# A change to a kernel

A Trainium2 kernel in raw Bass. Each change is traced through the code before it is run; then its result is given, and at the end why.

## The inputs

From the reference program:

~~~python
kernel_name = 'mk_decoder_preln_d1_seqx_r2_042e71'
~~~

The reference program's inputs, by name, type and shape:

~~~text
x: float32 [2, 2048, 512]
ctx_1024: float32 [2, 77, 512]
mask_BxS2_bk0: bool [2, 77]
L0_attn_Wq: float32 [512, 512]
L0_attn_bq: float32 [512]
L0_attn_Wk: float32 [512, 512]
L0_attn_bk: float32 [512]
L0_attn_Wv: float32 [512, 512]
L0_attn_bv: float32 [512]
L0_xattn_Wq: float32 [512, 32]
L0_xattn_bq: float32 [32]
L0_xattn_Wk: float32 [512, 32]
L0_xattn_bk: float32 [32]
L0_xattn_Wv: float32 [512, 32]
L0_xattn_bv: float32 [32]
L0_xattn_Wout: float32 [512, 512]
L0_xattn_bout: float32 [512]
L0_ffn_Wg: float32 [8, 512]
L0_ffn_W1: float32 [8, 512, 2048]
L0_ffn_W2: float32 [8, 1024, 512]
~~~

## The kernel

This version passes the check below. Parts that the changes do not touch are left out, as marked.

~~~python
from contextlib import ExitStack
import concourse.bass as bass
from concourse import mybir
F32 = mybir.dt.float32
F32R = mybir.dt.float32r
BF16 = mybir.dt.bfloat16
U32 = mybir.dt.uint32
I32 = mybir.dt.int32
U8 = mybir.dt.uint8
ALU = mybir.AluOpType
ACT = mybir.ActivationFunctionType
AX = mybir.AxisListType
P = 128
D = 512
KC = D // P
NB, S = 2, 2048
N = NB * S
GT = 512
NG = S // GT
TI = GT // P
# ... lines 21 to 24 left out
CK, XH = 77, 32
PADW = 96
EX, TOPK, INNER = 8, 2, 1024
CAP = int(N * TOPK * 1.25 / EX)
ET = CAP // P
# ... lines 30 to 32 left out
STG = 4
CHUNKS = [4, 4, 2]
GROUPS = NB * NG
# ... lines 36 to 47 left out
SOON, SOON_TILES = GROUPS - 2, 2
SOON_SLOTS = SOON_TILES * P
# ... lines 50 to 52 left out
TABLE = TRASH + N * TOPK
# ... lines 54 to 56 left out
def late_until(g, place):
    return sum(len(jobs) for at, jobs in LATE_AT.items() if at <= (g, place))
def decoder(nc, x, wq, wk, wv, bq, bk, bv, ctxT, xwqT, xbq, xwk, xbk, xwv4, xbv4, wout, bout,
            mask, wg, w1, w2, out):
    x3d = nc.dram_tensor("x3_rows", (N + P, D), F32, kind="Internal").ap()
    table = nc.dram_tensor("slot_table", (TABLE, 2), U32, kind="Internal").ap()
    spill = nc.dram_tensor("late_xT", (2, 2, P, KC * GT), F32, kind="Internal").ap()
# ... lines 64 to 72 left out
    def keep(name, shape, dt=F32):
        return place(name, shape, dt, keep_at)
# ... lines 75 to 91 left out
    tok = keep("tok", [P, TI, TOPK])
    toki = keep("toki", [P, TI, TOPK], I32)
    trash = keep("trash", [P, TI, TOPK])
    trashi = keep("trashi", [P, TI, TOPK], I32)
# ... lines 96 to 112 left out
    topi = keep("topi", [P, TI, EX], U32)
    gd_raw = keep("gd_raw", [P, TI])
    gd = keep("gd", [P, TI])
    ge = keep("ge", [P, TI])
    gs = keep("gs", [P, TI])
    gate = keep("gate", [P, TI, TOPK])
    ef = keep("ef", [P, TI, TOPK])
    oh = keep("oh", [P, TI, TOPK, EX])
    hot = keep("hot", [P, TI, EX], BF16)
    pos = keep("pos", [P, TI, EX])
    ohp = keep("ohp", [P, TI, TOPK, EX])
# ... lines 124 to 134 stand in the diff
    need_i = keep("need_i", [1, EX])
    zero8 = keep("zero8", [1, EX])
    metaf = keep("metaf", [1, 4, EX + 1])
    meta = keep("meta", [1, 4, EX + 1], U32)
    offs = keep("offs", [P, TI, TOPK])
    efs = keep("efs", [P, TI, TOPK])
    unused = keep("unused", [P, 1])
    used_soon = keep("used_soon", [P, 1])
    etab_soon = keep("etab_soon", [P, SOON_TILES, 2], U32)
    etab_next = keep("etab_next", [P, ET, 2], U32)
    etab = keep("etab", [P, len(CHUNKS) * TI, 2], U32)
    tabinit = keep("tabinit", [P, (EX + 1) * ET + SOON_TILES, 2], I32)
# ... lines 147 to 152 left out
    for q in range(2):
        slot_at.append(front_at[0])
        xT.append((fr(f"xT{q}_hi", [P, KC, GT], F32R), fr(f"xT{q}_lo", [P, KC, GT], F32R)))
    q_at = front_at[0]
    qT = [fr(f"qT{g}", [P, KC, GT]) for g in range(EARLY)]
# ... lines 158 to 174 left out
    zrow = fr("zrow", [P, D])
# ... lines 176 to 182 left out
    def alias(name, shape, dt, at):
        return place(name, shape, dt, [at])
# ... lines 185 to 187 left out
    xT2 = alias("xT2", [P, KC, GT], F32, one_at + 8192 * 6)
# ... lines 189 to 218 left out
    stage = [ff(f"stage{i}", [P, 1024]) for i in range(STG)]
    w2_hi = ff("w2_hi", [P, FJ, D], F32R)
    w2_lo = ff("w2_lo", [P, FJ, D], F32R)
    hg_hi = ff("hg_hi", [P, FJ, GT], F32R)
    hg_lo = ff("hg_lo", [P, FJ, GT], F32R)
    xe_hi = ff("xe_hi", [P, KC, GT], F32R)
    xe_lo = ff("xe_lo", [P, KC, GT], F32R)
    xg = ff("xg", [P, TI, D])
    gl = [ff(f"gl{i}", [P, GT]) for i in range(2)]
    hp = [ff(f"hp{i}", [P, GT]) for i in range(2)]
    ost = [ff(f"ost{i}", [P, D]) for i in range(4)]
    assert base + ffn_at[0] <= nc.sbuf_usable_end, ffn_at
    with ExitStack() as ctx:
        pg = ctx.enter_context(nc.psum_tensor("pg", [P, 4, 512], F32))
        pt = [ctx.enter_context(nc.psum_tensor(f"pt{i}", [P, 512], F32)) for i in range(2)]
        pj = [ctx.enter_context(nc.psum_tensor(f"pj{i}", [P, 512], F32)) for i in range(2)]
        def sem(name):
            return ctx.enter_context(nc.semaphore(name))
# ... lines 237 to 301 left out
        s_x2t = sem("x2_tile_ready")
        s_neg3 = sem("x2_means_ready")
        s_rstd3 = sem("x2_rstd_ready")
        s_xn3 = sem("xn3_ready")
        s_lg = sem("logits_ready")
        s_gd = sem("gate_diff_ready")
        s_ge = sem("gate_exp_ready")
        s_hot = sem("onehot_ready")
# ... lines 310 to 318 stand in the diff
        s_wst = [sem(f"w_piece_loaded{i}") for i in range(STG)]
        s_w_hi = sem("w_hi_ready")
        s_w_lo = sem("w_lo_ready")
        s_etab = sem("expert_table_loaded")
        s_etc = sem("expert_table_copied")
        s_xg0 = [sem(f"first_rows_gathered{i}") for i in range(CHUNKS[0])]
        s_xg = sem("rows_gathered")
        s_xet = sem("xe_psum_ready")
        s_xehi = sem("xe_hi_ready")
        s_xelo = sem("xe_lo_ready")
        s_h = sem("h_psum_ready")
        s_gl = sem("gelu_ready")
        s_hp = sem("gelu_gate_ready")
        s_hghi = sem("hg_hi_ready")
        s_hglo = sem("hg_lo_ready")
        s_y = sem("expert_out_psum_ready")
        s_yev = sem("expert_out_scaled")
        s_add = sem("rows_added")
# ... lines 337 to 343 stand in the diff
        def wait_alone(engine, semaphore, value):
            if not isinstance(value, int):
                engine.to_reg(value)
            engine.wait_ge(s_const, 2)
            engine.wait_ge(semaphore, value)
        def rows_ready(engine, s):
            if s:
                engine.wait_ge(s_xn, s)
# ... lines 352 to 354 left out
        def _(sp):
# ... lines 356 to 376 left out
            sp.dma_start(table_t, tabinit[:].bitcast(U32)).then_inc(s_init, 16)
# ... lines 378 to 398 left out
            def dst(s):
                t = stage[s % STG]
                return t[:] if s < W1P else t[:].rearrange("p (f n) -> p f n", f=2)
            def first_pieces(pieces):
                for s in pieces:
                    if s >= STG:
                        sp.wait_ge(s_w_lo, s - STG + 1)
                    sp.dma_start(dst(s), piece(0, s)).then_inc(s_wst[s % STG], 16)
            for g in range(GROUPS):
                if g == GROUPS - 2:
# ... lines 409 to 415 stand in the diff
                if g == SOON:
                    first_pieces(range(STG, STG + 2))
                if g == GROUPS - 1:
                    first_pieces(range(STG + 2, STG + 6))
                for q in range(2):
                    if g == RELOAD_AT[q]:
                        sp.wait_ge(s_proj, JA + (q + 1) * KC)
                        sp.wait_ge(s_spill, 64)
                        for half in range(2):
                            sp.dma_start(xT[q][half][:].bitcast(F32).rearrange("p k t -> p (k t)"), spill[q, half]
                                         ).then_inc(s_reload[q], 16)
                sp.wait_ge(s_xn3, (g + 1) * TI)
                sp.dma_start(x3_g[g], xn3[:]).then_inc(s_x3, 16)
                if g + 4 < GROUPS:
# ... lines 430 to 441 stand in the diff
                        sp.wait_ge(s_etc, e)
                        sp.dma_start(etab_next[:], table_t[:, bass.ds(e * ET + SOON_TILES, ET)]).then_inc(s_etab, 16)
                    sp.wait_ge(s_w_lo, e * WP + s - STG + 1)
                    if s < W1P:
                        src = w1[bass.ds(e, 1), s].rearrange("o p n -> (o p) n")
                    else:
                        src = w2[bass.ds(e, 1)].rearrange("o (q f p) n -> (o q) p f n",
                                                          q=W2P, p=P)[s - W1P]
                    sp.dma_start(dst(s), src).then_inc(s_wst[s % STG], 16)
            sp.wait_ge(s_etc, EX)
            sp.dma_start(etab_next[:], table_t[:, EX * ET + SOON_TILES:(EX + 1) * ET + SOON_TILES]).then_inc(s_etab, 16)
            tiles = sp.value_load(meta[0:1, 1, EX:EX + 1], min_val=0, max_val=EX * ET + SOON_TILES)
            wait_alone(sp, s_add, 16 + 16 * tiles)
        @block.gpsimd
        def _(pool):
# ... lines 457 to 462 left out
            def inverse_std(q):
                step(p.tensor_scalar(var_e[q][:], mv[q][:, :, 1], LN_EPS, None, ALU.add))
                return p.tensor_tensor(rstd[q][:], var_e[q][:], half_neg[:], ALU.pow)
            def inverse_std_of(q, squares):
                step(p.tensor_scalar(var_e[q][:], squares[:], 1.0 / D, LN_EPS, ALU.mult, ALU.add))
                return p.tensor_tensor(rstd[q][:], var_e[q][:], half_neg[:], ALU.pow)
            def rstd_in(s):
# ... lines 470 to 474 left out
                p.tensor_scalar(neg_mean[0][:], mv[0][:, :, 0], -1.0, None, ALU.mult)
                step(inverse_std(0))
                p.tensor_tensor(shift[0][:], neg_mean[0][:], rstd[0][:], ALU.mult).then_inc(s_rstd, 1)
# ... lines 478 to 481 left out
            p.memset(zrow[:], 0.0)
# ... lines 483 to 485 left out
            step(p.iota(tabinit[:, :, 0], pattern=[[0, (EX + 1) * ET + SOON_TILES]], base=N, channel_multiplier=1))
# ... lines 487 to 496 left out
            p.memset(metaf[:, 1, 0:1], float(SOON_TILES))
            p.memset(metaf[:, 2, 0:1], 1.0)
            p.iota(iota8i[:], pattern=[[1, EX]], base=0, channel_multiplier=0)
            p.iota(toki[:], pattern=[[P, TI], [0, TOPK]], base=0, channel_multiplier=1)
            p.iota(trashi[:], pattern=[[TOPK * P, TI], [P, TOPK]], base=TRASH,
                   channel_multiplier=1).then_inc(s_const, 1)
            pool.wait_ge(s_const, 2)
            p.dma_start(out[N:N + P, :], zrow[:]).then_inc(s_add, 16)
            def k_sums(s, tiles):
                for i in tiles:
# ... lines 507 to 511 left out
                    else:
                        pool.wait_ge(s_ks, s * TI + i)
                        ins = p.tensor_tensor(k_sum[:], k_sum[:], kf[i % 2][:], ALU.add)
                    ins.then_inc(s_ks, 1)
            for s in range(GROUPS):
                if s == 0:
                    k_sums(s, range(2))
                if s + 1 < GROUPS:
                    rstd_in(s + 1)
# ... lines 521 to 527 stand in the diff
                    if s == 0:
                        pool.wait_ge(s_o, TI)
                    p.tensor_tensor(qT[s // KC][:, s % KC, :], fe[s % 2][:], frl[s % 2][:],
                                    ALU.add).then_inc(s_fmq, 1)
            def rstd_1(g):
                pool.wait_ge(s_sq, max(8 * g, TI))
                inverse_std_of(0, sq1).then_inc(s_rstd1, 1)
            def sigma(g):
                pool.wait_ge(s_s2, g + 1)
                step(p.tensor_scalar(sig[:, 0], mv2[:, :, 1], CK / (CK - 1.0), None, ALU.mult))
                p.tensor_tensor(sig[:, 1], sig[:, 0], half_pos[:], ALU.pow).then_inc(s_sig, 1)
            def norm3(g):
                pool.wait_ge(s_sq, min(8 * g + 12, 8 * GROUPS))
                if g:
                    pool.wait_ge(s_xn3, g * TI)
                step(inverse_std_of(1, sq3))
                p.tensor_tensor(shift[1][:], neg3[:], rstd[1][:], ALU.mult).then_inc(s_rstd3, 1)
# ... lines 545 to 555 stand in the diff
                for i in range(SOON_TILES):
                    p.indirect_dma_start(
                        out=xg[:, i, :], out_offset=None, in_=x3d,
                        in_offset=bass.IndirectOffsetOnAxis(ap=etab_soon[:, i, 0:1], axis=0)).then_inc(s_xg, 16)
            def add_soon():
                for i in range(SOON_TILES):
                    pool.wait_ge(s_yev, i + 2)
                    pool.wait_ge(s_add, 16 + 16 * i)
# ... lines 564 to 579 stand in the diff
            for g in range(GROUPS):
                if g >= 1:
                    scatter(g - 1, range(0, TI * TOPK // 2 - 1))
                    late_q(late(g - 1, 1))
                    scatter(g - 1, range(TI * TOPK // 2 - 1, TI * TOPK - 2))
                late_q(late(g - 1, 2))
                if g + 1 < GROUPS:
                    if g >= 1:
                        scatter(g - 1, range(TI * TOPK - 2, TI * TOPK))
                    rstd_1(g + 1)
# ... lines 590 to 602 stand in the diff
                        out=xg[:, i, :], out_offset=None, in_=x3d,
                        in_offset=bass.IndirectOffsetOnAxis(ap=src_tab[:, t0 + i, 0:1], axis=0)
                    ).then_inc(s_xg, 16)
            pool.wait_ge(s_meta, 1)
            pool.wait_ge(s_etab, 32)
            pool.wait_ge(s_x3, 16 * GROUPS)
            pool.wait_ge(s_xet, SOON_TILES)
            for i in range(CHUNKS[0]):
# ... lines 611 to 617 stand in the diff
                pool.wait_ge(s_xg0[i], 16)
            pool.wait_ge(s_etab, 48)
            with pool.Fori(0, EX) as e:
                count = pool.value_load(meta[0:1, 0, bass.ds(e, 1)], min_val=0, max_val=CAP)
                tb = pool.value_load(meta[0:1, 1, bass.ds(e, 1)], min_val=SOON_TILES, max_val=EX * ET + SOON_TILES)
                tb_next = pool.value_load(meta[0:1, 1, bass.ds(e + 1, 1)], min_val=SOON_TILES, max_val=EX * ET + SOON_TILES)
                wait_alone(pool, s_add, 16 + 16 * tb)
                p.tensor_copy(etab[:, 0:ET], etab_next[:]).then_inc(s_etc, 1)
                wait_alone(pool, s_etc, e + 1)
                def ahead(c, tiles, from_next):
                    wait_alone(pool, s_xet, tb + 4 * c + CHUNKS[c])
                    if from_next:
                        wait_alone(pool, s_etab, 16 * (e + 4))
                        gather(etab_next, 0, tiles)
                    else:
                        gather(etab, 4 * (c + 1), tiles)
                def add_rows(c):
                    for i in range(CHUNKS[c]):
                        t = 4 * c + i
                        wait_alone(pool, s_yev, tb + t + 2)
                        wait_alone(pool, s_add, 16 + 16 * (tb + t))
                        p.indirect_dma_start(
                            out=out, out_offset=bass.IndirectOffsetOnAxis(ap=etab[:, t, 0:1], axis=0),
                            in_=ost[i][:], in_offset=None, compute_op=ALU.add).then_inc(s_add, 16)
                with pool.If(count > 4 * P):
                    ahead(0, CHUNKS[1], False)
                    add_rows(0)
                    with pool.If(count > 8 * P):
                        ahead(1, CHUNKS[2], False)
                        add_rows(1)
                        ahead(2, CHUNKS[0], True)
                        add_rows(2)
                    with pool.Else():
                        ahead(1, CHUNKS[0], True)
                        add_rows(1)
                with pool.Else():
                    ahead(0, CHUNKS[0], True)
# ... lines 655 to 657 left out
        def _(act):
# ... lines 659 to 735 left out
            def turned_rows(to, tiles, bank):
                for i in tiles:
                    turned(to[:, :, i * P:(i + 1) * P], (bank + i) % 2)
            def late_q(jobs):
                for s in jobs:
# ... lines 741 to 745 left out
                    i, c = s % 2, slice(s % KC, s % KC + 1)
# ... lines 747 to 753 left out
            def squares(g, pair, means, negative, to):
                act.wait_ge(means, 2 * g + pair + 1)
                for i in range(2 * pair, 2 * pair + 2):
# ... lines 757 to 760 left out
                    a.activation(junk[i % 2][:], xr[g % 4][:, i, :], ACT.Square, bias=negative[:, i:i + 1],
                                 accum_out=to[:, i:i + 1]).then_inc(s_sq, 1)
# ... lines 763 to 780 left out
            def gate_exp(g):
                act.wait_ge(s_gd, g + 1)
                a.activation(ge[:], gd[:], ACT.Exp).then_inc(s_ge, 1)
# ... lines 784 to 786 left out
            def split(e, s):
                act.wait_ge(s_wst[s % STG], e * (16 * WP // STG) + 16 * (s // STG + 1))
                a.activation(w_dst(s), stage[s % STG][:], ACT.Copy).then_inc(s_w_hi, 1)
# ... lines 790 to 802 left out
            for g in range(GROUPS):
# ... lines 804 to 809 left out
                    turned_rows(xT2, range(2), 1)
                    late_q(late(g, 0))
                    squares_1(g + 1, 1)
                    turned_rows(xT2, range(2, TI), 1)
                if g == GROUPS - 1:
                    rows_hi(0, range(SOON_TILES))
                    for s in range(2, STG):
                        split(0, s)
                squares_3(g)
# ... lines 819 to 826 stand in the diff
                if j < FJ:
                    act.wait_ge(s_h, j + 1)
                    if j >= 2:
                        act.wait_ge(s_hp, j - 1)
                    a.activation(gl[j % 2][:, 0:SOON_SLOTS], pg[:, j % 2, 0:SOON_SLOTS], ACT.Gelu).then_inc(s_gl, 1)
                if j >= 1:
                    act.wait_ge(s_hp, j)
                    a.activation(soon_hi[:, j - 1, :], hp[(j - 1) % 2][:, 0:SOON_SLOTS], ACT.Copy).then_inc(s_hghi, 1)
                if j == 0:
                    split(0, STG)
                if j == 1:
                    split(0, STG + 1)
                    split(0, STG + 2)
                if j == 2:
                    normalise3(GROUPS - 1)
                if j == 3:
                    split(0, STG + 3)
                if j == 4:
# ... lines 845 to 851 stand in the diff
                rows_hi(SOON_TILES, range(2 * i, 2 * i + 2))
            act.wait_ge(s_meta, 1)
            with act.Fori(0, EX) as e:
                count = act.value_load(meta[0:1, 0, bass.ds(e, 1)], min_val=0, max_val=CAP)
                tb = act.value_load(meta[0:1, 1, bass.ds(e, 1)], min_val=SOON_TILES, max_val=EX * ET + SOON_TILES)
                ib = act.value_load(meta[0:1, 2, bass.ds(e, 1)], min_val=1, max_val=EX * 3 + 1)
                three_chunks = act.value_load(meta[0:1, 3, bass.ds(e, 1)], min_val=0, max_val=1)
                with act.Fori(0, len(CHUNKS)) as c:
                    left = act.snap(count - c * (4 * P), min_val=-8 * P, max_val=CAP)
                    first = act.snap(tb + c * 4, min_val=SOON_TILES, max_val=EX * ET + 10)
                    next_is_full = act.snap(three_chunks * (c % 2) < 1, min_val=0, max_val=1)
                    following = act.snap(first + 2 + (c < 2) * 2, min_val=2, max_val=EX * ET + 14)
# ... lines 864 to 866 left out
                    def out_scaled(i):
# ... lines 868 to 871 left out
                        a.activation(ost[i][:], pj[i % 2][:], ACT.Copy,
                                     scale=etab[:, bass.ds(c * 4 + i, 1), 1:2].rearrange("p o w -> p (o w)").bitcast(F32)
# ... lines 874 to 879 left out
                    with act.If(left > 0):
                        for j in range(FJ + 1):
# ... lines 882 to 891 left out
                            if j < 2:
                                with act.If(own_weights > 0):
                                    act.wait_ge(s_y, first + 1)
                                    for s in range(W1P + 2 * j, W1P + 2 * j + 2):
                                        split(e, s)
                            if j >= 1:
                                with act.If(weights_next > 0):
                                    split(e + 1, j - 1)
# ... lines 900 to 908 left out
        def _(pe):
# ... lines 910 to 950 left out
            def xattn_scores():
                pe.wait_ge(s_xev, 1)
                for m in range(KC):
                    to = pt[1][:, m * NB * CK:(m + 1) * NB * CK] if m < 3 else pt[0][:, 0:NB * CK]
                    mm(to, xwqT_sb[:, m * P:(m + 1) * P], kT[:], start=True, stop=True)
# ... lines 956 to 977 left out
            def project(s):
                x_hi, x_lo = xT[s % 2]
                for j in range(JOBS[s]):
# ... lines 981 to 1002 left out
                    if j < TI:
                        tk = slice(j * P, (j + 1) * P)
# ... lines 1005 to 1011 left out
                    else:
                        q_job(o, slice((j - TI) * P, (j - TI + 1) * P), x_hi, x_lo)
            def gram(s, tiles):
                if s % NG == 0 and tiles[0] == 0 and s:
                    pe.wait_ge(s_gev, 2 * (s // NG))
                for i in tiles:
                    pe.wait_ge(s_xnlo, s * TI + i + 1)
                    pe.wait_ge(s_klo, s * TI + i + 1)
                    for c in range(KC):
                        m = slice(c * P, (c + 1) * P)
# ... lines 1022 to 1028 left out
            def keys_values(b):
# ... lines 1030 to 1034 left out
                for m in range(KC):
                    cols = slice(m * P, (m + 1) * P)
# ... lines 1037 to 1056 left out
            def late_q(g, place):
                for s in late(g, place):
# ... lines 1059 to 1068 left out
                    q_job(pj[BANK[s]][:], slice(s % KC * P, (s % KC + 1) * P), *xT[s // KC % 2])
# ... lines 1070 to 1096 left out
            def turn_x1(g, tiles):
                at = {}
                for i in tiles:
                    pe.wait_ge(s_x1, g * TI + i + 1)
                    to = bank((1 + i) % 2)
                    for k in range(KC):
                        ins = nc.tensor.transpose(to[:, k * P:(k + 1) * P], xr[g % 4][:, i, k * P:(k + 1) * P],
                                                  ident[:])
                    ins.then_inc(s_bt, 1)
                    at[i] = nt[0]
                return at
            def scores(g, at):
# ... lines 1109 to 1111 left out
                for i in range(TI):
                    pe.wait_ge(s_btev, at[i])
# ... lines 1114 to 1117 left out
            def turn_exp(g):
                pe.wait_ge(s_e, g + 1)
                to = bank(0)
                for i in range(TI):
                    ins = nc.tensor.transpose(to[0:CK, i * P:(i + 1) * P], sc[:, i, :], ident[:])
                ins.then_inc(s_bt, 1)
                return nt[0]
            def sums(g, at):
                b = g // NG
                pe.wait_ge(s_btev, at)
# ... lines 1128 to 1150 left out
            def turn_soon():
                pe.wait_ge(s_xg, 16 * SOON_TILES)
                for i in range(SOON_TILES):
# ... lines 1154 to 1193 left out
            def turn_first_rows(tiles):
                for i in tiles:
                    pe.wait_ge(s_xg0[i], 16)
                    if i >= 2:
                        pe.wait_ge(s_xelo, SOON_TILES + i - 1)
# ... lines 1199 to 1201 left out
            pe.wait_ge(s_xelo, SOON_TILES)
            for j in range(FJ):
# ... lines 1204 to 1208 left out
                for half in range(2):
                    m = slice(half * P, (half + 1) * P)
# ... lines 1211 to 1218 left out
            for i in range(SOON_TILES):
                m = slice(i * P, (i + 1) * P)
# ... lines 1221 to 1227 left out
                if i == 0:
                    pe.wait_ge(s_meta, 1)
                    for r, value in ((at_e, 0), (at_c, 0), (at_first, SOON_TILES), (at_done, FJ)):
# ... lines 1231 to 1233 left out
            with pe.Fori(0, EX * len(CHUNKS)):
                with pe.If(pe.snap(at_e, min_val=0, max_val=EX) < EX):
# ... lines 1236 to 1238 left out
                    first = pe.snap(at_first, min_val=SOON_TILES, max_val=EX * ET + SOON_TILES)
                    done = pe.snap(at_done, min_val=FJ, max_val=(EX * 3 + 1) * FJ)
                    following = pe.snap(first + 2 + (c < 2) * 2, min_val=2, max_val=EX * ET + 14)
                    def up(tiles):
                        w = tiles * P
                        pe.wait_ge(s_xelo, following)
                        for j in range(FJ):
# ... lines 1246 to 1248 left out
                            for half in range(2):
                                m = slice(half * P, (half + 1) * P)
# ... lines 1251 to 1262 left out
                    def out_tile(i):
                        m = slice(i * P, (i + 1) * P)
# ... lines 1265 to 1284 left out
                    gathered = pe.snap((first + (c < 2) * 2) * 16 + next_is_full * 32, min_val=32,
                                       max_val=16 * (EX * ET + 18))
# ... lines 1287 to 1290 left out
                    pe.reg_load(at_next, meta[0:1, 0, bass.ds(e + 1, 1)])
# ... lines 1292 to 1310 left out
        def _(dve):
# ... lines 1312 to 1318 left out
            def link(ins):
                links[0] += 1
                ins.then_inc(s_dve, 1)
                dve.wait_ge(s_dve, links[0])
# ... lines 1323 to 1332 left out
            def normalise_first():
                dve.wait_ge(s_rstd, 1)
                for i in range(TI):
                    v.tensor_scalar(xn[:, i, :], x_in[:, i, :], mv[0][:, i, 0:1], rstd[0][:, i:i + 1],
                                    ALU.subtract, ALU.mult).then_inc(s_xn0, 1)
            def key_bias(s, j):
# ... lines 1339 to 1342 left out
                v.tensor_tensor(kb[j % 2][:], pj[j % 2][:], bk_all[:], ALU.add).then_inc(s_kb, 1)
# ... lines 1344 to 1352 left out
            def job(s, j):
# ... lines 1354 to 1361 left out
                v.scalar_tensor_tensor(dst, fe[j % 2][:], 1.0, frl[j % 2][:], ALU.min, ALU.add
# ... lines 1363 to 1376 left out
            def xattn_inputs():
                dve.wait_ge(s_const, 2)
                v.tensor_copy(iota8[:], iota8i[:]).then_inc(s_hglo, 1)
                v.tensor_copy(tok[:], toki[:])
                v.tensor_copy(trash[:], trashi[:])
                dve.wait_ge(s_xattn_in, 16 * XATTN_LOADS)
                dve.wait_ge(s_wout_in, 16 * WOUT_LOADS)
                v.tensor_scalar(maskc[:], mask_sb[:], -1e-32, None, ALU.mult)
                v.tensor_copy(bq_b[:], xbq_sb[:].broadcast_to([XH, P]))
                link(v.tensor_reduce(xwq_sum[:], xwqT_sb[:], AX.X, ALU.add))
                link(v.tensor_scalar(xwq_sum[:], xwq_sum[:], 1.0 / D, None, ALU.mult))
                v.tensor_scalar(xwqT_sb[:], xwqT_sb[:], xwq_sum[:], None, ALU.subtract)
            def xattn_keys_out():
                dve.wait_ge(s_xset, 1)
                v.tensor_scalar(kT[:], pt[0][0:XH, 0:NB * CK], xbk_sb[:], float(D) ** -0.5, ALU.add, ALU.mult)
                v.tensor_scalar(vT[:], pt[0][:, 256:256 + NB * CK], xbv_sb[:], None, ALU.add)
                for k in range(KC):
                    ins = v.scalar_tensor_tensor(wgp[:, k, :], pt[1][:, 0:EX], -1.0 / D, wg_sb[:, k, :],
                                                 ALU.mult, ALU.add)
# ... lines 1396 to 1417 left out
            def next_stats(s):
                dve.wait_ge(s_xin, 16 * s)
                dve.wait_ge(s_rstd, s)
                link(stats(x_in, 0, range(TI)))
# ... lines 1422 to 1425 left out
            link(ins)
# ... lines 1427 to 1443 left out
            for s in range(GROUPS):
# ... lines 1445 to 1448 left out
                if s == 0:
# ... lines 1450 to 1452 left out
                    v.tensor_scalar(bq_neg[:], bq_c[:], -1.0, None, ALU.mult)
# ... lines 1454 to 1459 left out
                for j in range(JOBS[s] + 2):
# ... lines 1461 to 1470 left out
                    if j == 0 and ahead:
                        link(stats(x_in, 0, range(2, TI)))
# ... lines 1473 to 1488 left out
            def attention_out(g, pair):
# ... lines 1490 to 1495 left out
                for q in range(2):
                    dve.wait_ge(s_o, g * TI + 2 * pair + q + 1)
                    ins = v.tensor_scalar(den[:, q], pg[:, 2 * q:2 * q + 2, HD:HD + 3 * HW + 1:HW],
                                          Z_EPS, None, ALU.add)
                link(ins)
                for q in range(2):
                    ins = v.reciprocal(zz[:, q], den[:, q])
                link(ins)
                for q in range(2):
                    v.tensor_tensor(
                        kf[q][:].rearrange("p (a h c) -> p a h c", a=2, h=4),
                        pg[:, 2 * q:2 * q + 2, 0:4 * HW].rearrange("p a (h w) -> p a h w", w=HW)[:, :, :, 0:HD],
                        zz[:, q].unsqueeze(3).broadcast_to([P, 2, 4, HD]), ALU.mult).then_inc(s_oev, 1)
                dve.wait_ge(s_oev, g * TI + 2 * pair + 2)
                for q in range(2):
                    i = 2 * pair + q
                    v.scalar_tensor_tensor(x1[:, i, :], kf[q][:], 1.0, x1[:, i, :], ALU.mult, ALU.add,
                                           accum_out=sum1[:, i:i + 1]).then_inc(s_x1, 1)
                dve.wait_ge(s_x1, g * TI + 2 * pair + 2)
                two = slice(2 * pair, 2 * pair + 2)
                v.tensor_scalar(neg1[:, two], sum1[:, two], -1.0 / D, None, ALU.mult).then_inc(s_neg1, 1)
            def score_stats(g):
                dve.wait_ge(s_rstd1, g + 1)
                dve.wait_ge(s_s, g + 1)
                for i in range(TI):
                    ins = v.scalar_tensor_tensor(sc[:, i, :], pj[0][:, i * PADW:i * PADW + CK], rstd[0][:, i:i + 1],
                                                 sbias[:, g // NG, :], ALU.mult, ALU.add)
# ... lines 1523 to 1528 left out
                link(ins)
# ... lines 1530 to 1532 left out
            def softmax(g):
                dve.wait_ge(s_sig, g + 1)
                link(v.tensor_scalar(sig[:, 2], sig[:, 1], SIG_EPS, None, ALU.add))
                link(v.reciprocal(sig[:, 3], sig[:, 2]))
                v.scalar_tensor_tensor(nbias[:], mv2[:, :, 0], -1.0, sig[:, 3], ALU.mult, ALU.mult).then_inc(s_ex, 1)
            def logits(g):
# ... lines 1539 to 1543 left out
                link(v.tensor_tensor(lgs[:], lgs[:], sinv[:].unsqueeze(2).broadcast_to([P, TI, EX]), ALU.mult))
                v.tensor_tensor(lg[:], lgs[:], lgx[g % 2][:], ALU.add).then_inc(s_lg, 1)
            def route(g):
# ... lines 1547 to 1549 left out
                link(ins)
                for i in range(TI):
                    ins = v.max_index(topi[:, i, :], top[:, i, :], lg[:, i, :])
                link(v.tensor_tensor(gd_raw[:], top[:, :, 1], top[:, :, 0], ALU.subtract))
                link(v.tensor_copy(ef[:], topi[:, :, 0:TOPK]))
                link(v.tensor_tensor(oh[:].rearrange("p i k e -> p (i k) e"),
                                     ef[:].rearrange("p i k -> p (i k)").unsqueeze(2).broadcast_to([P, TI * TOPK, EX]),
                                     iota8[:].unsqueeze(1).broadcast_to([P, TI * TOPK, EX]), ALU.is_equal))
                v.tensor_tensor(hot[:], oh[:, :, 0, :], oh[:, :, 1, :], ALU.add).then_inc(s_hot, 1)
                link(v.tensor_scalar(offs[:], ef[:], 0.5, float(SOON_SLOTS) if g < SOON else used_soon[:, 0:1],
                                     ALU.is_gt, ALU.mult))
                link(v.scalar_tensor_tensor(efs[:], ef[:], float(CAP), offs[:], ALU.mult, ALU.add))
            def cross_out(g):
                x2 = xr[g % 4]
                for i in range(TI):
                    dve.wait_ge(s_x2p, g * TI + i + 1)
                    v.scalar_tensor_tensor(x2[:, i, :], pg[:, i, :], sinv[:, i:i + 1], x2[:, i, :],
                                           ALU.mult, ALU.add, accum_out=sum3[:, i:i + 1]).then_inc(s_x2t, 1)
                    if i % 2:
                        two = slice(i - 1, i + 1)
                        dve.wait_ge(s_x2t, g * TI + i + 1)
                        v.tensor_scalar(neg3[:, two], sum3[:, two], -1.0 / D, None, ALU.mult).then_inc(s_neg3, 1)
            def gate_diff(g):
                dve.wait_ge(s_rstd3, g + 1)
                v.tensor_tensor(gd[:], gd_raw[:], rstd[1][:], ALU.mult).then_inc(s_gd, 1)
            def positions_out(g):
                dve.wait_ge(s_pos, g + 1)
                link(v.tensor_tensor(pos[:], pj[1][:, 0:TI * EX].rearrange("p (i e) -> p i e", e=EX),
                                     carry[:].unsqueeze(1).broadcast_to([P, TI, EX]), ALU.add))
                v.tensor_tensor(carry[:], pj[1][:, TI * EX:(TI + 1) * EX], carry[:], ALU.add).then_inc(s_posev, 1)
            def gates(g):
                dve.wait_ge(s_ge, g + 1)
                link(v.tensor_scalar(gs[:], ge[:], 1.0, None, ALU.add))
                link(v.reciprocal(gate[:, :, 0], gs[:]))
                link(v.tensor_tensor(gate[:, :, 1], ge[:], gate[:, :, 0], ALU.mult))
            def slots(g):
                dve.wait_ge(s_posev, g + 1)
                link(v.tensor_tensor(ohp[:], oh[:], pos[:].unsqueeze(2).broadcast_to([P, TI, TOPK, EX]), ALU.mult))
                link(v.tensor_reduce(pe_[:], ohp[:], AX.X, ALU.add))
                v.scalar_tensor_tensor(slot[:], pe_[:], 0.0 if g < SOON else unused[:, 0:1], efs[:], ALU.add, ALU.add)
                link(v.tensor_scalar(kept[:], pe_[:], float(CAP), None, ALU.is_lt))
                link(v.tensor_tensor(slot[:], slot[:], trash[:], ALU.subtract))
                link(v.tensor_tensor(slot[:], slot[:], kept[:], ALU.mult))
                if g == SOON - 1:
                    link(v.tensor_scalar(unused[:], carry[:, 0:1], -1.0, float(SOON_SLOTS), ALU.mult, ALU.add))
# ... lines 1595 to 1614 stand in the diff
                for i in tiles:
                    dve.wait_ge(s_xehi, first + i + 1)
                    low(xe_lo[:, :, i * P:(i + 1) * P], pt[i % 2][:].rearrange("p (k t) -> p k t", k=KC),
                        xe_hi[:, :, i * P:(i + 1) * P]).then_inc(s_xelo, 1)
            def w_parts(s):
                if s < W1P:
                    return [t[:, s].rearrange("p k n -> p (k n)") for t in (w1_lo, w1_hi)]
                return [t[:, 2 * (s - W1P):2 * (s - W1P) + 2].rearrange("p f n -> p (f n)") for t in (w2_lo, w2_hi)]
            def split(e, s):
                dve.wait_ge(s_w_hi, e * WP + s + 1)
                lo, hi = w_parts(s)
                low(lo, stage[s % STG][:], hi).then_inc(s_w_lo, 1)
# ... lines 1627 to 1632 left out
            for g in range(GROUPS):
# ... lines 1634 to 1636 left out
                else:
                    for s in range(2):
                        split(0, s)
# ... lines 1640 to 1643 left out
                if more_groups:
                    cross_out(g)
                    positions_out(g)
                    score_stats(g + 1)
                    slots(g)
                    gate_diff(g)
                    softmax(g + 1)
                    gates(g)
                    pack_tokens(g)
                else:
                    cross_out(g)
# ... lines 1655 to 1663 stand in the diff
                step(v.tensor_scalar(cnt[:, 0:1], cnt[:, 0:1], used_soon[0:1, 0:1], 1.0, ALU.subtract, ALU.max))
                v.tensor_copy(metaf[:, 0, 0:EX], cnt[:])
                v.tensor_scalar(more[:, 0, :], cnt[:], float(CHUNKS[0] * P), None, ALU.is_gt)
                step(v.tensor_scalar(more[:, 1, :], cnt[:], float((CHUNKS[0] + CHUNKS[1]) * P), None, ALU.is_gt))
                v.scalar_tensor_tensor(need_i[:], more[:, 0, :], 1.0, more[:, 1, :], ALU.add, ALU.add)
                step(v.tensor_scalar(need_t[:], more[:, 0, :], float(CHUNKS[1]), float(CHUNKS[0]), ALU.mult, ALU.add))
                step(v.scalar_tensor_tensor(need_t[:], more[:, 1, :], float(CHUNKS[2]), need_t[:], ALU.mult, ALU.add))
                v.tensor_tensor_scan(metaf[:, 1, 1:EX + 1], need_t[:], zero8[:], float(SOON_TILES), ALU.add, ALU.add)
                step(v.tensor_tensor_scan(metaf[:, 2, 1:EX + 1], need_i[:], zero8[:], 1.0, ALU.add, ALU.add))
                step(v.tensor_copy(metaf[:, 3, 0:EX], more[:, 1, :]))
                v.tensor_copy(meta[:], metaf[:]).then_inc(s_meta, 1)
            for j in range(FJ + 1):
                if j < FJ:
                    dve.wait_ge(s_gl, j + 1)
                    dve.wait_ge(s_hglo, max(j, 1))
                    v.tensor_tensor(hp[j % 2][:, 0:SOON_SLOTS], gl[j % 2][:, 0:SOON_SLOTS],
                                    pg[:, 2 + j % 2, 0:SOON_SLOTS], ALU.mult).then_inc(s_hp, 1)
                if j >= 1:
                    dve.wait_ge(s_hghi, j)
                    dve.wait_ge(s_hp, j)
                    low(soon_lo[:, j - 1, :], hp[(j - 1) % 2][:, 0:SOON_SLOTS], soon_hi[:, j - 1, :]).then_inc(s_hglo, 1)
                if j == 4:
                    dve.wait_ge(s_out, 16 * (GROUPS - 1))
                if j < FJ:
# ... lines 1688 to 1697 stand in the diff
                count = dve.value_load(meta[0:1, 0, bass.ds(e, 1)], min_val=0, max_val=CAP)
                tb = dve.value_load(meta[0:1, 1, bass.ds(e, 1)], min_val=SOON_TILES, max_val=EX * ET + SOON_TILES)
                ib = dve.value_load(meta[0:1, 2, bass.ds(e, 1)], min_val=1, max_val=EX * 3 + 1)
                three_chunks = dve.value_load(meta[0:1, 3, bass.ds(e, 1)], min_val=0, max_val=1)
                with dve.Fori(0, len(CHUNKS)) as c:
                    left = dve.snap(count - c * (4 * P), min_val=-8 * P, max_val=CAP)
                    next_is_full = dve.snap(three_chunks * (c % 2) < 1, min_val=0, max_val=1)
                    following = dve.snap(tb + c * 4 + 2 + (c < 2) * 2, min_val=2, max_val=EX * ET + 14)
                    done = dve.snap((ib + c) * FJ, min_val=FJ, max_val=(EX * 3 + 3) * FJ)
# ... lines 1707 to 1713 left out
                    with dve.If(left > 0):
                        for j in range(FJ + 1):
                            if j < FJ:
                                dve.wait_ge(s_gl, done + (j + 1))
                                dve.wait_ge(s_hglo, done + max(j, 1))
                                v.tensor_tensor(hp[j % 2][:], gl[j % 2][:], pg[:, 2 + j % 2, :],
                                                ALU.mult).then_inc(s_hp, 1)
# ... lines 1721 to 1724 left out
                            if j < 2:
                                with dve.If(own_weights > 0):
                                    for s in range(W1P + 2 * j, W1P + 2 * j + 2):
                                        split(e, s)
                            if j >= 1:
                                with dve.If(weights_next > 0):
                                    split(e + 1, j - 1)
# ... lines 1732 to 1734 left out
def kernel(x, ctx_1024, mask_BxS2_bk0, L0_attn_Wq, L0_attn_bq, L0_attn_Wk, L0_attn_bk, L0_attn_Wv,
# ... lines 1736 to 1742 left out
    arrays = {
        "x": a(x).reshape(N, D),
# ... lines 1745 to 1762 left out
    args["out"] = nc.dram_tensor("out_rows", (N + P, D), F32, kind="ExternalOutput").ap()
    decoder(nc, **args)
    r = run_bass_kernel_spmd(nc, [arrays], core_ids=[0])
    return r.results[0]["out_rows"][:N].reshape(NB, S, D)
~~~

## The check

Each version is built for the chip and then run in the instruction-level simulator with its race detector on. The run must end, and the outputs must be finite and agree with the reference within bounds. A version can fail by a data race, a semaphore race, a deadlock, NaN or inf, wrong values, a read of memory that it has not written, or a refusal by the build. The simulator fills memory that was never written with NaN and refuses most reads of bytes that still belong to an earlier tile.

## Change 1, to the kernel above

~~~diff
--- before.py
+++ after.py
@@ -124,11 +124,8 @@
     pe_ = keep("pe_", [P, TI, TOPK])
     kept = keep("kept", [P, TI, TOPK])
     slot = keep("slot", [P, TI, TOPK])
-    dest = keep("dest", [P, TI * TOPK], U32)
-    dest_tok = keep("dest_tok", [P, TI * TOPK], U32)
-    pack_last = keep("pack_last", [P, TI * TOPK, 2], U32)
-    dest_gate = keep("dest_gate", [P, TI * TOPK], U32)
-    pack = keep("pack", [P, TI * TOPK, 2], U32)
+    dest = [keep(f"dest{b}", [P, TI * TOPK], U32) for b in range(2)]
+    pack = [keep(f"pack{b}", [P, TI * TOPK, 2], U32) for b in range(2)]
     cnt = keep("cnt", [1, EX])
     more = keep("more", [1, 2, EX])
     need_t = keep("need_t", [1, EX])
@@ -310,9 +307,8 @@
         s_pos = sem("positions_psum_ready")
         s_posev = sem("positions_copied")
         s_dest = sem("slots_ready")
-        s_scat = sem("slots_written")
-        s_gates = sem("last_gates_ready")
-        s_gscat = sem("last_gates_written")
+        s_scat = [sem(f"slots_written{b}") for b in range(2)]
+        s_zero = sem("spare_rows_zeroed")
         s_out = sem("x2_stored")
         s_x3 = sem("x3_stored")
         s_meta = sem("meta_ready")
@@ -337,7 +333,6 @@
         x_g = x.rearrange("(g i p) d -> g p i d", g=GROUPS, i=TI, p=P)
         out_g = out[0:N, :].rearrange("(g i p) d -> g p i d", g=GROUPS, i=TI, p=P)
         x3_g = x3d[0:N, :].rearrange("(g i p) d -> g p i d", g=GROUPS, i=TI, p=P)
-        table_words = table.rearrange("t (w o) -> (t w) o", o=1)
         table_t = table[0:TRASH, :].rearrange("(t p) w -> p t w", p=P)
         XATTN_LOADS, WOUT_LOADS, WQ_LOADS, WV_LOADS = 7, 5, 2, 2
         block = ctx.enter_context(nc.Block())
@@ -409,7 +404,8 @@
                     sp.wait_ge(s_o, GROUPS * TI)
                     first_pieces(range(STG))
                 if g == SOON:
-                    sp.wait_ge(s_scat, 16 + 16 * TI * TOPK * SOON)
+                    for b in range(2):
+                        sp.wait_ge(s_scat[b], 16 * TI * TOPK * (SOON // 2))
                     sp.dma_start(etab_soon[:], table_t[:, 0:SOON_TILES]).then_inc(s_etab, 16)
                 sp.wait_ge(s_x2t, (g + 1) * TI)
                 sp.dma_start(out_g[g], xr[g % 4][:]).then_inc(s_out, 16)
@@ -430,12 +426,11 @@
                     sp.wait_ge(s_out, 16 * (g + 1))
                     sp.dma_start(xr[g % 4][:], x_g[g + 4]).then_inc(s_xr[g % 4], 16)
             first_pieces(range(STG + 6, WP))
-            sp.wait_ge(s_scat, 16 + 16 * TI * TOPK * GROUPS)
-            sp.dma_start(etab_next[:], table_t[:, SOON_TILES:SOON_TILES + ET]).then_inc(s_etab, 16)
-            for i in range(CHUNKS[0]):
-                sp.wait_ge(s_xg0[i], 16)
-            sp.wait_ge(s_gscat, 16 * TI * TOPK)
-            sp.dma_start(etab_next[:], table_t[:, SOON_TILES:SOON_TILES + ET]).then_inc(s_etab, 16)
+            for b in range(2):
+                sp.wait_ge(s_scat[b], 16 * TI * TOPK * (GROUPS // 2))
+            for tiles in (slice(0, CHUNKS[0]), slice(CHUNKS[0], ET)):
+                sp.dma_start(etab_next[:, tiles, :], table_t[:, SOON_TILES + tiles.start:SOON_TILES + tiles.stop]
+                             ).then_inc(s_etab, 16)
             with sp.Fori(1, EX) as e:
                 for s in range(WP):
                     if s == STG // 2:
@@ -521,7 +516,7 @@
                 k_sums(s, range(2 if s == 0 else 0, TI))
                 if s == 1:
                     p.dma_start(x3d[SOON * GT:N + P, :].rearrange("(r p) d -> p r d", p=P),
-                                zrow[:].unsqueeze(1).to_broadcast([P, (N + P - SOON * GT) // P, D])).then_inc(s_scat, 16)
+                                zrow[:].unsqueeze(1).to_broadcast([P, (N + P - SOON * GT) // P, D])).then_inc(s_zero, 16)
             def late_q(jobs):
                 for s in jobs:
                     pool.wait_ge(s_lfeat, s + 1)
@@ -545,11 +540,9 @@
             def scatter(g, columns):
                 pool.wait_ge(s_dest, g + 1)
                 for c in columns:
-                    to, at, words = ((table, dest, pack[:, c, :]) if g < GROUPS - 1 else
-                                     (table_words, dest_tok, pack_last[:, c, 0:1]))
                     p.indirect_dma_start(
-                        out=to, out_offset=bass.IndirectOffsetOnAxis(ap=at[:, c:c + 1], axis=0),
-                        in_=words, in_offset=None).then_inc(s_scat, 16)
+                        out=table, out_offset=bass.IndirectOffsetOnAxis(ap=dest[g % 2][:, c:c + 1], axis=0),
+                        in_=pack[g % 2][:, c, :], in_offset=None).then_inc(s_scat[g % 2], 16)
             def gather_soon():
                 pool.wait_ge(s_etab, 16)
                 pool.wait_ge(s_x3, 16 * SOON)
@@ -564,16 +557,10 @@
                     p.indirect_dma_start(
                         out=out, out_offset=bass.IndirectOffsetOnAxis(ap=etab_soon[:, i, 0:1], axis=0),
                         in_=ost[i][:], in_offset=None, compute_op=ALU.add).then_inc(s_add, 16)
-            def scatter_last_gates():
-                pool.wait_ge(s_gates, 1)
-                for c in range(TI * TOPK):
-                    p.indirect_dma_start(
-                        out=table_words, out_offset=bass.IndirectOffsetOnAxis(ap=dest_gate[:, c:c + 1], axis=0),
-                        in_=pack_last[:, c, 1:2], in_offset=None).then_inc(s_gscat, 16)
             late_q(late(-1, 0))
             rstd_1(0)
             pool.wait_ge(s_init, 16)
-            pool.wait_ge(s_scat, 16)
+            pool.wait_ge(s_zero, 16)
             pool.wait_ge(s_add, 16)
             sigma(0)
             late_q(late(-1, 1))
@@ -590,13 +577,12 @@
                 late_q(late(g, 0))
                 if g + 1 == GROUPS:
                     scatter(g - 1, range(TI * TOPK - 2, TI * TOPK))
-                    scatter(g, range(TI * TOPK // 2))
                 norm3(g)
                 if g + 1 < GROUPS:
                     sigma(g + 1)
                 if g == SOON:
                     gather_soon()
-            scatter(GROUPS - 1, range(TI * TOPK // 2, TI * TOPK))
+            scatter(GROUPS - 1, range(TI * TOPK))
             def gather(src_tab, t0, tiles):
                 for i in range(tiles):
                     p.indirect_dma_start(
@@ -611,7 +597,6 @@
                 p.indirect_dma_start(
                     out=xg[:, i, :], out_offset=None, in_=x3d,
                     in_offset=bass.IndirectOffsetOnAxis(ap=etab_next[:, i, 0:1], axis=0)).then_inc(s_xg0[i], 16)
-            scatter_last_gates()
             pool.wait_ge(s_out, 16 * GROUPS)
             add_soon()
             for i in range(CHUNKS[0]):
@@ -819,8 +804,8 @@
                 if g == GROUPS - 2:
                     for s in range(2):
                         split(0, s)
+                gate_exp(g)
                 if g + 1 < GROUPS:
-                    gate_exp(g)
                     score_exp(g + 1)
                     late_q(late(g, 1))
             for j in range(FJ + 1):
@@ -845,7 +830,6 @@
                     act.wait_ge(s_out, 16 * (GROUPS - 1))
                 if 4 <= j < FJ:
                     split(0, W1P + j - 4)
-            gate_exp(GROUPS - 1)
             for i in range(SOON_TILES):
                 act.wait_ge(s_y, i + 2)
                 a.activation(ost[i][:], pj[i][:], ACT.Copy, scale=etab_soon[:, i, 1:2].bitcast(F32)).then_inc(s_yev, 1)
@@ -1595,20 +1579,15 @@
                     link(v.tensor_scalar(unused[:], unused[:], 0.0, None, ALU.max))
                     link(v.tensor_scalar(used_soon[:], unused[:], -1.0, float(SOON_SLOTS), ALU.mult, ALU.add))
             def pack_tokens(g):
-                dve.wait_ge(s_scat, 16 + 16 * TI * TOPK * g)
-                v.tensor_tensor(dest[:], slot[:].rearrange("p i k -> p (i k)"),
+                if g >= 2:
+                    dve.wait_ge(s_scat[g % 2], 16 * TI * TOPK * (g // 2))
+                v.tensor_tensor(dest[g % 2][:], slot[:].rearrange("p i k -> p (i k)"),
                                 trash[:].rearrange("p i k -> p (i k)"), ALU.add)
-                v.tensor_copy(pack[:, :, 0], tok[:].rearrange("p i k -> p (i k)"))
-                pack_gates(pack).then_inc(s_dest, 1)
+                v.tensor_copy(pack[g % 2][:, :, 0], tok[:].rearrange("p i k -> p (i k)"))
+                pack_gates(pack[g % 2]).then_inc(s_dest, 1)
                 dve.wait_ge(s_dest, g + 1)
                 v.tensor_scalar(tok[:], tok[:], float(GT), None, ALU.add)
                 link(v.tensor_scalar(trash[:], trash[:], float(GT * TOPK), None, ALU.add))
-            def pack_last_tokens():
-                link(v.tensor_tensor(slot[:], slot[:], trash[:], ALU.add))
-                flat = slot[:].rearrange("p i k -> p (i k)")
-                v.tensor_scalar(dest_tok[:], flat, 2.0, None, ALU.mult)
-                v.tensor_copy(pack_last[:, :, 0], tok[:].rearrange("p i k -> p (i k)")).then_inc(s_dest, 1)
-                v.tensor_scalar(dest_gate[:], flat, 2.0, 1.0, ALU.mult, ALU.add)
             def pack_gates(to):
                 return v.tensor_copy(to[:].bitcast(F32)[:, :, 1], gate[:].rearrange("p i k -> p (i k)"))
             def rows_lo_of(first, tiles):
@@ -1655,9 +1634,11 @@
                     rows_lo_of(0, range(SOON_TILES))
                     positions_out(g)
                     slots(g)
-                    pack_last_tokens()
-                    for s in range(2, STG):
-                        split(0, s)
+                    split(0, 2)
+                    gate_diff(g)
+                    split(0, 3)
+                    gates(g)
+                    pack_tokens(g)
             def counts():
                 n[0] = 0
                 step(v.tensor_scalar(cnt[:], carry[0:1, :], float(CAP), 1.0, ALU.min, ALU.max))
@@ -1688,10 +1669,6 @@
                     split(0, STG + j)
                 if j == 1:
                     counts()
-                if j == 3:
-                    gate_diff(GROUPS - 1)
-            gates(GROUPS - 1)
-            pack_gates(pack_last).then_inc(s_gates, 1)
             rows_lo_of(SOON_TILES, range(CHUNKS[0]))
             dve.wait_ge(s_meta, 1)
             with dve.Fori(0, EX) as e:
~~~

### Trace

1. The hunks, in the diff's order.
 - Tiles: `dest`, `dest_tok`, `pack_last`, `dest_gate` and `pack` become lists `dest[2]` and `pack[2]`.
 - Semaphores: `s_scat`, `s_gates` and `s_gscat` become `s_scat[2]` and `s_zero`.
 - The view `table_words` goes.
 - SP at `g == SOON`: two waits replace one before the `etab_soon` load.
 - SP after the groups: waits on both `s_scat`, then two slice loads into `etab_next`, each adding 16 to `s_etab`. The waits on `s_xg0` and `s_gscat` go.
 - Pool: the zeroing DMA signals `s_zero`; `scatter` picks a buffer by parity; `scatter_last_gates` goes; the startup wait moves to `s_zero`; group 7 scatters all 8 columns after the loop.
 - ACT: `gate_exp(7)` moves into the loop.
 - DVE: `pack_tokens` uses parity; `pack_last_tokens` goes; the last group runs `gate_diff`, `gates` and `pack_tokens`; the later copies go.

2. Constants: GROUPS = 2·4 = 8, SOON = 6, TI·TOPK = 8, CAP = 1280, ET = 10, CHUNKS[0] = 4. Old per-partition bytes were 32+32+64+32+64 = 224; new are 2·(32+64) = 192. Three semaphores are replaced by three. Space closes.

3. Buffer reuse. `pack_tokens(g)` waits `s_scat[g % 2]` for `16 * TI * TOPK * (g // 2)`. g=0 and 1 do not wait. g=2 waits 128, which is group 0's eight DMAs. g=5 waits 256 on index 1 (groups 1 and 3). g=7 waits 384 (groups 1, 3, 5). Can a later group meet such a wait? Group g's scatters need `s_dest` at g+1, which is raised after that wait. Each value is therefore a full total of everything issued on that semaphore. Closed. The writers of `dest[b]` and `pack[b]` both precede the `s_dest` increment, so scatter reads written bytes under the new names.

4. SP at g=6 waits 384 on both, i.e. groups 0,2,4 and 1,3,5. Group 6 cannot add before index 0 has reached 384, by `pack_tokens(6)`; group 7 likewise on index 1. The zeroing is no longer in the SP sum; is its order against the x3 stores of groups 6 and 7 lost? Pool waits `pool.wait_ge(s_zero, 16)` before its first scatter, and SP waits for scatters at g=6 before those stores. The order is carried through.

5. Groups 6 and 7 may now scatter into `table` together. Slots are distinct per token and expert, and dropped entries get `trash`, advanced by `GT * TOPK` per group, so destinations are distinct. Eight unordered scatters of one group already shared the table under the same distinctness.

6. Deadlock in the last group? DVE runs `cross_out(7)`, `rows_lo_of`, `positions_out`, `slots`, `split(0, 2)`, then `gate_diff(7)`, which needs `s_rstd3` at 8. That comes from Pool's `norm3(7)`, needing `s_sq` at 64 and `s_xn3` at 28. Pool reaches it after `scatter(6, 6..7)`, needing only `s_dest` 7; the removed `scatter(g, ...)` there would have needed 8. ACT does `rows_hi`, `split` 2 and 3, `squares_3(7)`, then `gate_exp(7)`, waiting `s_gd` 8. DVE's `gate_diff` supplies it; `split(0, 3)` needs `s_w_hi` 4, already raised by ACT; `gates(7)` needs `s_ge` 8. No cycle.

7. `gd` and `ge` reuse: `gate_diff(7)` follows `gates(6)` on DVE, which waited `s_ge` 7, so ACT has read the old `gd`. `gate_exp(7)` follows `s_gd` 8, raised after `gates(6)` linked its reads of `ge`. Closed. The printed part of `pack_gates(pack[1])` reads `gate` after the linked write of its second half.

8. SP tail: `first_pieces(range(STG + 6, WP))` needs `s_w_lo` from the DVE FJ loop, which comes after `pack_tokens(7)` and depends on no later Pool work in the printed lines. Then SP waits 512 on each `s_scat`: four groups of 128. Pool's `scatter(GROUPS - 1, range(TI * TOPK))` supplies the last 128. No hang.

9. The two `etab_next` loads. `s_etab` stands at 16 after `etab_soon`. The first slice covers tiles 0:4 and the second 4:10. Both run `.then_inc(s_etab, 16)` and nothing lies between them. Pool waits `pool.wait_ge(s_etab, 32)`, then gathers with `ap=etab_next[:, i, 0:1]` for i = 0..3. Can 32 be reached by the wrong increments? Each load spans 128 partitions, so the Trainium skill's DMA page gives 16 engines, each posting +1 as its own share ends. It adds that completion is not FIFO per issuing engine and that two in-flight DMAs sharing one semaphore let a wait pass early. Ten increments of the first slice and six of the second make 32 while tiles 0:4 are incomplete.

10. Does another wait close it? Before the gathers Pool waits `s_meta` 1, `s_etab` 32, `s_x3` 128 and `s_xet` 2; none follows either load. In the old code SP waited all `s_xg0[i]`, which followed Pool's wait on 32, before the second load. That removed block was the order. The later wait for 48 is the full total and sound, but comes after the gathers. So a wait at 32 can be met by increments of different DMAs.

11. Doubt on how strictly this is checked: `s_out` at `16 * (GROUPS - 1)` is waited while store 7 may also be under way, and the printed lines show no order between stores 6 and 7; surrounding lines are left out. On the other side, `s_wst[s % STG]`, `s_xr[g % 4]` and `s_xg0[i]` are split per in-flight transfer, exactly the separation `s_etab` lacks.

12. Remaining places. SP's rewrite of `etab_next` in the expert loop waits `s_etc` e, raised by Pool's copy after all `s_xg0` waits and `s_etab` 48, so removing SP's own `s_xg0` waits leaves no overwrite hazard. Later `s_etab` values 16·(e+4) still match the count of 48 before the loop. The gate words are in the table before either load.

13. Parity buffers, gate chain and scatter totals hold. The one fault is the intermediate wait at 32 with two unordered loads on `s_etab`. The expected first failure is a semaphore race there; a consequent unordered read of `etab_next` would be the same fault seen as memory. If the two loads are taken as finishing in queue order, the version would pass.

Verdict before the run: it fails with a semaphore race (chance of passing: 27 in 100).

### Result

The version failed with a semaphore race.

~~~text
SemaphoreRace: Pool (I-1056) waits for semaphore $198 expert_table_loaded >= 32, which can be met by SP (I-355) (incremented it to 32) and also by SP (I-356) (incremented it to 48): on hardware the wait may pass after either.
~~~

## Trying a fix

Steps 9 and 10 found this fault. I-355 is SP's load of tiles 0:4 and I-356 its load of tiles 4:10; both raise `s_etab` unordered, so Pool's wait for 32 can count either one's increments. The second load must be issued after the first has landed.

~~~diff
--- before.py
+++ after.py
@@ -429,5 +429,6 @@
             for b in range(2):
                 sp.wait_ge(s_scat[b], 16 * TI * TOPK * (GROUPS // 2))
-            for tiles in (slice(0, CHUNKS[0]), slice(CHUNKS[0], ET)):
+            for part, tiles in enumerate((slice(0, CHUNKS[0]), slice(CHUNKS[0], ET))):
+                sp.wait_ge(s_etab, 16 + 16 * part)
                 sp.dma_start(etab_next[:, tiles, :], table_t[:, SOON_TILES + tiles.start:SOON_TILES + tiles.stop]
                              ).then_inc(s_etab, 16)
~~~

SP waits for 16 before the first slice and 32 before the second. The second slice's increments then follow all those that Pool's wait for 32 counts. Totals stay 32 and 48, so the loop's 16·(e+4) still fits. The soon load and the first slice complete without later Pool work, so no cycle arises. What remains is a fault that this one hid, perhaps in the moved gate chain or left-out lines. Chance of passing: 89 in 100.

The patched version passed the check.

The pass confirms the order chosen: with SP waiting for 32 before the second slice, Pool's wait for 32 is safe. It cures the fault, though nothing was run on a chip. It gives up the overlap of the two slice loads. The wait for 16 before the first slice is redundant: Pool meets it in `gather_soon()`, before issuing group 7's scatters, whose completion SP awaits. The run did not test the two waits apart.

## Why change 1 failed

The deciding rule comes from the Trainium skill's DMA page: engines post their increments independently, so with two DMAs in flight on one semaphore a wait can pass before the first has landed. Before the change, SP waited for every `s_xg0[i]` before the second load, and those gathers follow Pool's wait. By the same page a chip could be harmed too: Pool could gather with indices not yet landed (not run).

The trace in hindsight. The verdict before the run was right. Step 9 decided it with 16 + 10 + 6 = 32, and step 10 rightly found that the removed `s_xg0` waits had been the order. The recounts hold: 224 against 192 bytes, 384 at SOON, 512 at the end, 48 before the expert loop. Step 5 is wrong on what is new: the old code already let groups 6 and 7 scatter together, because `pack_last_tokens` had no wait on `s_scat`. The change adds earlier neighbouring pairs, such as groups 0 and 1. The argument from distinct destinations serves for them as well.

The result settles the doubt that closed step 13, that the loads might be taken as finishing in queue order: the checker does not take them so. A wait below the final total is not in itself a fault: the patched version still waits for 32 of 48, and passes because the later increments follow those counted.

Step 11's doubt about `s_out` at 112 rested partly on left-out lines. The patched version leaves those waits as they are, so the check did not object, but nothing is settled for a chip.

To carry over. When a change leaves two DMAs that raise one semaphore with no order between them, check each wait below their full total: if something must start on the first transfer alone, two cures are to give that transfer its own semaphore, or to order the second transfer's increments after those that the wait counts or after the wait itself, as the old `s_xg0` waits did.
